# A change to a kernel

A Trainium2 kernel in Tile. Each change is traced through the code before it is run; then its result is given, and at the end why.

## The inputs

From the reference program:

~~~python
kernel_name = 'mk_gnn_preln_d1_gnn_r8_98e71b'
_drawn_inputs = setup_inputs
def setup_inputs(seed: int=0):
    np.random.seed(seed)
    _w = jnp.asarray
    def _rec_inputs():
        import jax
        import jax.numpy as jnp
        _gk = jax.random.key(seed)
        x = -0.0005121 + 1.001 * jax.random.normal(jax.random.fold_in(_gk, 1), (12500, 64), jnp.float32)
        _s = jax.random.randint(jax.random.fold_in(_gk, 2), (100000,), 0, 12500, jnp.int32)
        _d = jax.random.randint(jax.random.fold_in(_gk, 3), (100000,), 0, 12500, jnp.int32)
        _loop = jnp.arange(12500, dtype=jnp.int32)
        src = jnp.concatenate([_s, _d, _loop])
        dst = jnp.concatenate([_d, _s, _loop])
        _o = jnp.argsort(dst, stable=True)
        src = src[_o]
        dst = dst[_o]
        edge_weight1 = jax.random.uniform(jax.random.fold_in(_gk, 12), (212500, 1), jnp.float32, 0.0, 0.999999)
        return (x, src, dst, edge_weight1)
    x, src, dst, edge_weight1 = _rec_inputs()
    def _L0_gnn_setup():
        import jax, jax.numpy as jnp
        import numpy as np
        N_NODES = 6250
        N_EDGES = 100000
        NODE_NF = 64
        HIDDEN_NF = 128
        def _linear_params(key, fan_in, fan_out):
            kw, kb = jax.random.split(key)
            bound = 1.0 / np.sqrt(fan_in)
            W = jax.random.uniform(kw, (fan_in, fan_out), minval=-bound, maxval=bound, dtype=jnp.float32)
            b = jax.random.uniform(kb, (fan_out,), minval=-bound, maxval=bound, dtype=jnp.float32)
            return (W, b)
        key = jax.random.key(seed)
        ks = jax.random.split(key, 8)
        h = jax.random.normal(ks[0], (N_NODES, NODE_NF), dtype=jnp.float32)
        row = jax.random.randint(ks[1], (N_EDGES,), 0, N_NODES)
        col = jax.random.randint(ks[2], (N_EDGES,), 0, N_NODES)
        dist = jax.random.uniform(ks[3], (N_EDGES, 1), dtype=jnp.float32)
        eW1, eb1 = _linear_params(ks[4], 2 * NODE_NF + 1, HIDDEN_NF)
        eW2, eb2 = _linear_params(ks[5], HIDDEN_NF, HIDDEN_NF)
        nW1, nb1 = _linear_params(ks[6], HIDDEN_NF + NODE_NF, HIDDEN_NF)
        nW2, nb2 = _linear_params(ks[7], HIDDEN_NF, NODE_NF)
        return {'h': h, 'row': row, 'col': col, 'dist': dist, 'eW1': eW1, 'eb1': eb1, 'eW2': eW2, 'eb2': eb2, 'nW1': nW1, 'nb1': nb1, 'nW2': nW2, 'nb2': nb2}
    _L0_gnn_all = _L0_gnn_setup()
    _L0_gnn_in = {k: v for k, v in _L0_gnn_all.items() if k in ('eW1', 'eb1', 'eW2', 'eb2', 'nW1', 'nb1', 'nW2', 'nb2')}
    del _L0_gnn_all
    return {'x': x, 'src': src, 'dst': dst, 'edge_weight1': edge_weight1, 'L0_gnn_eW1': _L0_gnn_in['eW1'], 'L0_gnn_eb1': _L0_gnn_in['eb1'], 'L0_gnn_eW2': _L0_gnn_in['eW2'], 'L0_gnn_eb2': _L0_gnn_in['eb2'], 'L0_gnn_nW1': _L0_gnn_in['nW1'], 'L0_gnn_nb1': _L0_gnn_in['nb1'], 'L0_gnn_nW2': _L0_gnn_in['nW2'], 'L0_gnn_nb2': _L0_gnn_in['nb2']}
def setup_inputs(seed=0):
    import zlib
    import numpy as np
    out = dict(_drawn_inputs(seed))
    spreads = {}
    factors = {'edge_weight1': 43.543, 'L0_gnn_eb1': 2.706, 'L0_gnn_nb1': 4.602}
    for name, (base, spread) in spreads.items():
        noise = np.random.default_rng([zlib.crc32(name.encode()), seed]).standard_normal(out[name].shape)
        drawn = base * np.exp(spread * noise) if base else spread * noise
        out[name] = jnp.asarray(drawn.astype(out[name].dtype))
    for name, factor in factors.items():
        out[name] = (out[name] * factor).astype(out[name].dtype)
    return out
~~~

## The kernel

This version passes the check below. Parts that the changes do not touch are left out, as marked.

~~~python
# ... lines 1 to 3 stand in the diff
import concourse.tile as tile
from concourse import mybir
from concourse._compat import with_exitstack
from concourse.masks import make_identity
F32 = mybir.dt.float32
F16 = mybir.dt.float16
BF16 = mybir.dt.bfloat16
I32 = mybir.dt.int32
AF = mybir.ActivationFunctionType
OP = mybir.AluOpType
AX = mybir.AxisListType
PSUM = bass.MemoryType.PSUM
DRAM = bass.MemoryType.DRAM
P = 128
L = 125
WL = 30
STEP = 15
SPAN = 7 * STEP + WL
FRONT = 16
FEW = 12
NQR = 4
BLK = 1024
QR = BLK // NQR
TB = BLK // P
PAIR = 2 * BLK
BEYOND = 20
G = 4
W = 144
EPS = 1e-5
LEVELS = [(1, 18, 0), (1, 32, 0), (2, 58, 32), (2, 79, 96), (2, 101, 96), (2, 123, 96), (2, 145, 96), (2, 165, 128)]
LEVELS += [(1, 184, 0), (1, 194, 32), (1, 202, 96), (1, 208, 128)]
ENDS = [P * sum(n for n, _, _ in LEVELS[: w + 1]) for w in range(len(LEVELS))]
SURE = [end - spare for end, (_, _, spare) in zip(ENDS, LEVELS)]
# ... lines 37 to 43 stand in the diff
def rows_of(ap, parts):
    return bass.AP(tensor=ap.tensor, offset=ap.offset, ap=[[0, parts], [1, ap.shape[-1]]])
@with_exitstack
def tile_gnn(ctx: ExitStack, tc: tile.TileContext, x, src, dst, ew, eW1, eb1, eW2, eb2, nW1, nb1, nW2, nb2, out):
    nc = tc.nc
    N, D = x.shape
    H = eW2.shape[0]
    E = src.shape[0]
    assert D == 64 and H == P and N % L == 0
    NB = N // L
    assert NB % G == 0 and NB <= P
# ... lines 55 to 57 left out
    assert LEVELS[-1][1] == -(-E // BLK) and PAD < BLK and PAD % FEW == 0 and (-PAD) % QR >= FEW
    const = ctx.enter_context(tc.tile_pool(name="const", bufs=1))
    dram = ctx.enter_context(tc.tile_pool(name="dram", bufs=1, space=DRAM))
    q = dram.tile([(NB * CAP + 1) * P, W], F32, name="q")
    zeros = const.tile([ZP, P * G * W // ZP], F32, name="zeros")
    nc.gpsimd.memset(zeros, 0.0)
    quads = q[: NB * ROWS, :].rearrange("(b s) w -> b (s w)", s=G * ROWS)
    fills = [
        (w, B, r)
        for w, (_, _, spare) in enumerate(LEVELS)
        for r in range(SURE[w], ENDS[w], P)
        for B in range(0, NB // G, ZB)
    ]
    ready_at = {w: FILL0 + FILL_EACH * i + FILL_LATE for i, (w, _, _) in enumerate(fills)}
    filled = {w: [] for w in ready_at}
    def fill(w, B, r):
        part = quads[B : B + ZB, r * G * W : min(r + P, ENDS[w]) * G * W].rearrange("b (r n) -> r b n", r=ZP)
        i = nc.scalar.dma_start(part, zeros[:, None, : part.shape[-1]].to_broadcast(list(part.shape))).ins
        for group in ("rows", "loads"):
            tc.declare_no_dep(i, group=group, reason="rows of ranks that lie before the empty slots")
        tc.add_to_no_dep_group(f"fills{w}", i)
        filled[w].append(i.name)
    def rows16(dma, to, of):
        for part in (slice(0, 112), slice(112, L)):
            dma(to[part], of[part])
    CH = 12
    NE, EARLY = 16, 30
    x_rows = x.rearrange("(l b) d -> l b d", b=NB)
    ident = const.tile([P, P], F32, name="ident")
    make_identity(nc, ident)
    identb = const.tile([P, P], BF16, name="identb")
    nc.vector.tensor_copy(identb, ident)
# ... lines 90 to 95 left out
    nodes_i = const.tile([P, L], I32, name="nodes_i")
    nc.gpsimd.iota(nodes_i, pattern=[[1, L]], base=1, channel_multiplier=0)
# ... lines 98 to 101 left out
    nodes1 = const.tile([P, L], F32, name="nodes1")
    nc.vector.tensor_copy(nodes1, nodes_i)
    w1 = const.tile([P, 2, H], F32, name="w1")
    w1n = const.tile([P, H], F32, name="w1n")
    for a in range(2):
        half = slice(a * D, (a + 1) * D)
        nc.gpsimd.dma_start(w1[half, :, :], eW1[: 2 * D, :].rearrange("(s k) f -> k s f", s=2))
        nc.gpsimd.dma_start(w1n[half, :], nW1[:D, :])
# ... lines 110 to 113 left out
    w2 = const.tile([P, H], F32, name="w2")
    nc.gpsimd.dma_start(w2, eW2)
    w1g = const.tile([P, H], F32, name="w1g")
    nc.gpsimd.dma_start(w1g, nW1[D:, :])
# ... lines 118 to 120 left out
    nc.gpsimd.dma_start(nb1c, bass.AP(tensor=nb1.tensor, offset=nb1.offset, ap=[[1, P], [1, 1]]))
    b2r = const.tile([1, G, H], F32, name="b2r")
    nc.gpsimd.dma_start(b2r, bass.AP(tensor=eb2.tensor, offset=eb2.offset, ap=[[0, 1], [0, G], [1, H]]))
    eb2r = b2r[:, 0, :]
    nb2b = const.tile([P, D], F32, name="nb2b")
    nc.gpsimd.dma_start(nb2b, rows_of(nb2, P))
    same = const.tile([P, 1], F32, name="same")
# ... lines 128 to 131 left out
    nc.vector.scalar_tensor_tensor(same, plus, -32.0, part, op0=OP.mult, op1=OP.add)
    nc.vector.tensor_scalar(plus, same, float(WL + 1), None, op0=OP.is_equal)
    nc.vector.scalar_tensor_tensor(same, plus, -1e6, same, op0=OP.mult, op1=OP.add)
    ones = const.tile([1, P], F32, name="ones")
    nc.vector.memset(ones, 1.0)
    before = const.tile([P, P], BF16, name="before")
    nc.vector.tensor_scalar(before, ahead_i, 0.0, float(G), op0=OP.is_gt, op1=OP.mult)
    rest = const.tile([P, P], BF16, name="rest")
    nc.vector.tensor_scalar(rest, ahead_i, 0.5, float(G), op0=OP.is_lt, op1=OP.mult)
    early = const.tile([P, TB, TB], F32, name="early")
    nc.vector.tensor_scalar(early, early_i, 0.0, float(G), op0=OP.is_gt, op1=OP.mult)
    flag_i = const.tile([1, 1], I32, name="flag_i")
    bad = const.tile([P, 2], F32, name="bad")
    nc.vector.memset(bad, 0.0)
    ta = dram.tile([P * NB, H], F32, name="ta")
    tb = dram.tile([P * NB, H], F32, name="tb")
# ... lines 148 to 163 stand in the diff
    numbers = const.tile([P, NB, TB], BF16, name="numbers")
    nc.vector.tensor_copy(numbers, nodes1[:, :NB, None].to_broadcast([P, NB, TB]))
    locE = const.tile([P, 2 * TB, NP], F32, name="locE")
    offE = const.tile([P, 2 * TB, NP], F32, name="offE")
    base_i = const.tile([1, NP], I32, name="base_i")
    NW = 3
    wins = [const.tile([P, 2, 2, H], F32, name=f"win{i}") for i in range(NW)]
    for win in wins:
        nc.vector.memset(win, 0.0)
    def extra_rows(dma):
        dma(tb0[:FRONT], zeros[:FRONT, :H])
        for win in wins:
            for i, row in enumerate((eW1[2 * D : 2 * D + 1, :], eb1)):
                of = bass.AP(tensor=row.tensor, offset=row.offset, ap=[[0, 2], [0, 2], [1, H]])
                for a in range(2):
                    dma(win[a * 32 + WL + i :: 64, :, a, :], of)
    out_rows = out.rearrange("(l b) d -> l b d", b=NB)
    def nodes_in(B, sb):
        b = B * G
        xr = sb.tile([L, G, D], F32, name="xr")
        rows16(nc.sync.dma_start, xr, x_rows[:, b : b + G, :])
        nc.gpsimd.tensor_tensor(xr, xr, nb2b[:L, None, :].to_broadcast([L, G, D]), op=OP.add)
        zh = sb.tile([P, 2, G // 2, L], F32, name="zh")
        nc.sync.dma_start(zh, zd[:, B])
        return xr, zh
    def node_part(B, ps, sb, tag):
        b = B * G
        hr = sb.tile([P, G // 2, P], F32, name="hrn", tag="hr")
        nc.sync.dma_start(hr, hd[:, b // 2 : b // 2 + G // 2, :])
        for _ in range(6):
            yield
        z = [ps.tile([P, G // 2, L], F32, name="zp", tag=tag) for _ in range(2)]
        for a in range(2):
            half = slice(a * D, (a + 1) * D)
            nc.tensor.matmul(z[a], w1n[half, :], hr[half, :, :L], start=True, stop=True)
        zh = sb.tile([P, G, H], F32, name="zn", tag="got")
        zh = zh.rearrange("p b h -> p (b h)")[:, : G * L].rearrange("p (a i l) -> p a i l", a=2, l=L)
        for a in range(2):
            nc.scalar.copy(zh[:, a], z[a])
        yield
        nc.sync.dma_start(zd[:, B], zh)
        yield
    unsent = []
# ... lines 207 to 222 stand in the diff
        for t in range(G):
            nc.tensor.matmul(o[:, t, :], zs[:, t % 2, t // 2, :], w2n, start=True, stop=True)
        yield
        os_ = sb.tile([L, G, D], F32, name="os")
        nc.vector.tensor_tensor(os_, o, xr, op=OP.add)
        unsent.append((out_rows[:, b : b + G, :], os_))
    NQ = 4
# ... lines 230 to 247 stand in the diff
        sums = []
        blk, lists = {}, {}
        nblocks = -(-E // BLK)
        needed = [min(w for w, (_, end, _) in enumerate(LEVELS) if s < end) for s in range(nblocks)]
        def load_rows(s):
            if s < nblocks:
                p, g = s // 2, s % 2
                if g == 0:
                    bc = ld.tile([P, 2, QR], BF16, name="bc")
                    lists[p] = [bc, None]
                bc, _ = lists[p]
                if g == 0 or p == 0:
                    m = 1 if p == 0 else 2
                    r = dests[p, 0, g]
                    of = bass.AP(tensor=r.tensor, offset=r.offset, ap=[[2 * QR, NQR], [0, 32], [1, m * QR]])
                    nc.sync.dma_start(bc[:, g : g + m].rearrange("p g e -> p (g e)"), of)
                blk[s] = [bc[:, g]]
        def windows(p):
            table, front, end = (tb, FRONT, NB * P) if 2 * p >= EARLY else (tb0, 0, NE * P)
            if p == 0:
                table, end = tb0[: FRONT + G * P], G * P
            assert 2 * p < EARLY or len(done_b) == NB // G
            at = nc.sync.value_load(base_i[:, p : p + 1], min_val=front, max_val=FRONT + end - SPAN)
            for a in range(NQR):
                rows = table[bass.ds(at - front, SPAN), :]
                of = [[H, WL], [NQR * STEP * H, 2], [1, H]]
                of = bass.AP(tensor=rows.tensor, offset=rows.offset + a * STEP * H, ap=of)
                nc.sync.dma_start(wins[p % NW][a * 32 : a * 32 + WL, :, a % 2, :], of)
# ... lines 276 to 285 left out
        def weights(s):
            if s < nblocks:
# ... lines 288 to 291 left out
                if m == 2 or e0 + BLK <= E:
                    of = bass.AP(tensor=ew.tensor, offset=ew.offset + e0, ap=[[QR, NQR], [BLK, m], [1, QR]])
                    nc.sync.dma_start(lists[p][1][WL::32, g : g + m, :], of)
                else:
                    for a in range(NQR):
                        m = min(QR, E - e0 - a * QR)
                        if m > 0:
                            of = bass.AP(tensor=ew.tensor, offset=ew.offset + e0 + a * QR, ap=[[m, 1], [1, m]])
                            nc.sync.dma_start(pick[a * 32 + WL : a * 32 + WL + 1, :m], of)
        def count(s):
# ... lines 302 to 341 left out
            if g == 0:
                assert p in scaled
                both = bkB[:, p, :].rearrange("p (g t) -> p g t", g=2)
                wide = [P, 2, TB, TB]
# ... lines 346 to 357 left out
            to = top.tile([P, TB], I32, name="to")
# ... lines 359 to 363 left out
        def send(s):
            p, g = s // 2, s % 2
            assert p in scaled
            _, win, pick, to = blk.pop(s)
# ... lines 368 to 372 left out
            for t in range(2):
                for i, n_of in enumerate(halves):
                    if n_of[t]:
                        at = slice(64 * i, 64 * i + 64)
                        nc.tensor.matmul(
                            qps[i][:, t, : n_of[t]], pick[at, t * P : (t + 1) * P], win[at, : n_of[t]], start=True, stop=True
                        )
            parts = []
            for i, qp in enumerate(qps):
                qs = qsp.tile([P, 2, 2, W], F32, name="qs")
                same = [(slice(0, 2), 2)] if halves[i] == [2, 2] else [
                    (slice(t, t + 1), k) for t, k in enumerate(halves[i]) if k
                ]
                for ts, k in same:
                    nc.scalar.copy(qs[:, ts, :k, :H], qp[:, ts, :k, :])
                parts.append((i, same, qs))
            for i, same, qs in parts:
                places = locE[:, g * TB : (g + 1) * TB, p].rearrange("p (i a t) -> p i t a", a=2, i=2)
                for ts, k in same:
                    at = places[:, i, ts, :k]
                    nc.scalar.copy(qs[:, ts, :k, H:], at[:, :, :, None].to_broadcast(list(at.shape) + [W - H]))
                for a in range(2):
                    for t in range(2):
# ... lines 396 to 399 left out
                        ins = nc.gpsimd.indirect_dma_start(
                            out=q[:],
                            out_offset=bass.IndirectOffsetOnAxis(ap=to[:k, j : j + 1], axis=0),
                            in_=qs[:k, t, a, :],
                            in_offset=None,
                        ).ins
                        tc.declare_no_dep(ins, group="rows", reason="each edge has a row of its own")
                        tc.declare_no_dep(ins, group="loads", reason="loaded ranks were full before")
                        for w in filled:
                            if s < ready_at[w]:
                                tc.declare_no_dep(ins, group=f"fills{w}", reason="ranks before the empty slots")
                            for zeroed in filled[w] if s >= ready_at[w] else []:
                                tc.add_manual_dep(ins, zeroed, AFTER)
                        tc.add_to_no_dep_group("rows", ins)
                        tc.add_to_no_dep_group(f"rows{needed[s]}", ins)
                        last_rows[s] = ins
                yield
        last_rows = {}
        def send_all(s0, s1):
            for s in range(s0, s1):
                load(s + 2)
                i, rest = divmod(s - FILL0, FILL_EACH)
                if rest == 0 and 0 <= i < len(fills):
                    fill(*fills[i])
                for j, _ in enumerate(itertools.zip_longest(send(s), count(s + 1))):
# ... lines 425 to 457 stand in the diff
                if lap and not ndp and B <= LAST_KEPT:
                    a = kept[B] = lap[0].tile([P, G, H], F32, name=f"al{B}")
# ... lines 460 to 553 stand in the diff
            xs = xs[:, :n, :]
            wide = [P, n, D]
            mean = fp.tile([P, NE], F32, name="mean")[:, :n]
            nc.vector.tensor_reduce(mean, xs, AX.X, OP.add)
            nc.vector.tensor_scalar(mean, mean, 1.0 / D, None, op0=OP.mult)
            cen = fp1.tile([P, NE, D], F32, name="cen")[:, :n]
            nc.vector.tensor_tensor(cen, xs, mean[:, :, None].to_broadcast(wide), op=OP.subtract)
            if early:
# ... lines 562 to 571 left out
            nc.vector.scalar_tensor_tensor(xs, cen, 0.0, var[:, :, None].to_broadcast(wide), op0=OP.max, op1=OP.mult)
            yield
        def turned(xs, g):
            ht = mm.tile([P, G // 2, P], F32, name="ht", tag="mm")
            for i in range(G // 2):
                nc.tensor.transpose(
                    ht[:, i, :], xs[:, g + 2 * i : g + 2 * i + 2, :].rearrange("p j d -> p (j d)"), ident
                )
            hr = fp.tile([P, G // 2, P], F32, name="hr")
            nc.scalar.copy(hr, ht)
            return hr
        def first_rows(g):
# ... lines 584 to 590 stand in the diff
        def loaded(b0, n, xs):
            for part_ in (slice(0, 112), slice(112, L)):
                nc.sync.dma_start(xs[part_, :n, :], x_rows[part_, b0 : b0 + n, :])
            yield
        def normed(b0, n, xs):
            yield from norm(xs, n)
            yield
            ready.add(b0)
        def products(b0, g, xs):
            assert b0 in ready
            b = b0 + g
            hr = turned(xs, g)
            yield
            if b // G in FIRST_KEPT:
# ... lines 605 to 617 stand in the diff
            yield
        def turns(todo, width):
            todo, doing = [x if type(x) is tuple else (None, x) for x in todo], []
            while todo or doing:
                if todo and len(doing) < width and (todo[0][0] is None or todo[0][0] in ready):
                    doing.append(todo.pop(0)[1])
                for d in list(doing):
                    if next(d, 0) == 0:
                        doing.remove(d)
                    else:
                        yield
        def destinations():
# ... lines 630 to 632 left out
            nc.vector.tensor_scalar(lim, part[:NP], EARLY / 2 - 0.5, float((NB - NE) * P), op0=OP.is_gt, op1=OP.mult)
# ... lines 634 to 640 left out
            nc.scalar.copy(f, dstR)
            assert -(-LAST // QR) == 2 * NQR - 1
# ... lines 643 to 648 left out
            for g in range(2):
                nc.vector.tensor_tensor(
                    rowsD[:, :, g, :],
                    fv[:, NQR * g : NQR * (g + 1), :],
                    lo[:, NQR * g : NQR * (g + 1), None].to_broadcast([NP, NQR, QR]),
# ... lines 654 to 658 left out
            lot = mm.tile([1, NP], F32, name="lot", tag="mm")
            nc.tensor.transpose(lot, base, ident[:NP, :NP])
            nc.scalar.copy(base_i, lot)
            yield
        def by_edges():
            for k0 in range(0, 2 * TB, 4):
                tr = mm.tile([P, 4, NP], F32, name="tr", tag="mm")
                for k in range(4):
                    nc.tensor.transpose(tr[:, k, :], sf[:, (k0 + k) * P : (k0 + k + 1) * P], ident[:NP, :NP])
                nc.scalar.add(srcE[:, k0 : k0 + 4, :], tr, float(NB + 1))
                yield
        def sources(p0, p1):
            v, loc = srcE[:, :, p0:p1], locE[:, :, p0:p1]
            nc.vector.tensor_scalar(loc, v, 0.5 - NB / 2 - (NB + 1), 1.0 / NB, op0=OP.add, op1=OP.mult)
            nc.vector.tensor_scalar(loc, loc, float(3 * 2**22), None, op0=OP.add)
            nc.vector.tensor_scalar(loc, loc, -float(3 * 2**22), None, op0=OP.add)
            yield
            nc.vector.tensor_scalar(loc, loc, 1.0, None, op0=OP.add)
            nc.vector.scalar_tensor_tensor(bkE[:, :, p0:p1], loc, -float(NB), v, op0=OP.mult, op1=OP.add)
# ... lines 678 to 690 left out
        def scale(p0, p1):
# ... lines 692 to 697 left out
            nc.vector.scalar_tensor_tensor(offE[:, :, p0:p1], q4, float(ROWS * G - G), v, op0=OP.mult, op1=OP.add)
            scaled.update(range(p0, p1))
        def checks():
            ends = lp.tile([NP, 2, 2 * NQR], F32, name="ends")
            for i, (op, sign, limit) in enumerate(((OP.max, 1.0, WL - 0.5), (OP.min, -1.0, 0.5))):
# ... lines 703 to 708 left out
        def groups():
            starts = list(range(0, NB, CH))
            size = lambda b0: min(CH, NB - b0)
            of = [(b0, size(b0), xss[i % len(xss)]) for i, b0 in enumerate(starts)]
            todo = [loaded(*of[0]), loaded(*of[1]), normed(*of[0])]
            for i, b0 in enumerate(starts):
                if i + 2 < len(starts):
                    todo.append((b0, loaded(*of[i + 2])))
                todo += [(b0, products(b0, g, of[i][2])) for g in range(0, size(b0), G)]
                if i + 1 < len(starts):
                    todo.insert(len(todo) - size(b0) // G + 1, normed(*of[i + 1]))
# ... lines 720 to 725 stand in the diff
        fp1 = feeding.enter_context(tc.tile_pool(name="fp1", bufs=1, side="right"))
        xss = [fp1.tile([P, CH, D], F32, name=f"xs{i}") for i in range(3)]
        for xs in xss:
            nc.gpsimd.memset(xs, 0.0)
        with tc.tile_pool(name="lists", bufs=1, side="right") as lp:
            x0 = lp.tile([P, NE, D], F32, name="x0")
            x0_rows = x[: NE * P, :].rearrange("(j p) d -> p j d", p=P)
            nc.sync.dma_start(x0[:, :G, :], x0_rows[:, :G, :])
# ... lines 734 to 744 left out
            vec = lambda v, lo_, n, m: bass.AP(tensor=v.tensor, offset=v.offset + lo_, ap=[[m, n], [1, m]])
            for to, v, queue in ((dstR, dst, nc.scalar), (srcR, src, nc.sync)):
                for p0, p1 in ((0, 96), (96, NP - 1)):
                    queue.dma_start(to[p0:p1, :], vec(v, p0 * PAIR, p1 - p0, PAIR))
                queue.dma_start(to[NP - 1 : NP, :LAST], vec(v, (NP - 1) * PAIR, 1, LAST))
            last = bass.AP(tensor=dst.tensor, offset=dst.offset + E - FEW, ap=[[PAD, 1], [0, PAD // FEW], [1, FEW]])
            nc.scalar.dma_start(dstR[NP - 1 : NP, LAST:].rearrange("p (r e) -> p r e", e=FEW), last)
            root = lp.tile([1, 1], F32, name="root")
            nc.scalar.activation(root, ones[:, :1], AF.Sqrt)
# ... lines 754 to 757 left out
            next(near)
            next(places)
            list(near)
            next(table)
            next(places)
            nc.scalar.copy(sf[:, :BLK], srcR[:, :BLK])
            list(table)
            nc.scalar.copy(sf[:, BLK:], srcR[:, BLK:])
            list(places)
            load_rows(0)
            load_rows(1)
            next(far)
            list(by_edges())
            list(sources(0, FIRST))
            list(scale(0, FIRST))
            load(0)
            counting = count(0)
            next(counting)
            todo = groups()
            list(counting)
            load(1)
            for _ in range(2):
                list(todo.pop(0))
            sending = send_all(0, 2 * FIRST)
            feed = itertools.chain(far, *(first_rows(g) for g in range(G, NE, G)))
            for _ in range(2 * PIECES):
                next(sending)
                for _ in range(2):
                    next(feed, None)
            list(feed)
            windows(1)
            later = turns([node_part(B, mm, fp, "mm") for B in range(NB // G)], 3)
            feed = itertools.chain(sources(FIRST, NP), scale(FIRST, NP), checks(), turns(todo, 3), later)
            for _ in sending:
                for _ in range(4):
                    next(feed, None)
# ... lines 794 to 803 stand in the diff
        LEAD = 3 * PIECES
        total = PIECES * (nblocks - 2 * FIRST)
        goal_of = lambda w: min(PIECES * (LEVELS[w][1] - 2 * FIRST) + LEAD, total)
        for done in range(1, goal_of(0) + 1):
            next(pieces)
            for _ in range(3):
                next(feed, None)
        for i in range(NQ):
            fetch(i)
# ... lines 813 to 820 stand in the diff
            for s in turn:
                if s is None:
                    while len(marks) > 1 and at >= marks[1][0]:
                        marks.pop(0)
                    if len(marks) > 1:
                        (t0, n0), (t1, n1) = marks[:2]
                        goal = n0 + (n1 - n0) * (at + 1 - t0) / (t1 - t0)
                        while done + 1 <= goal + 0.001:
                            next(pieces, None)
                            done += 1
                    at += 1
                    for _ in range(2):
# ... lines 833 to 848 stand in the diff
                nc.vector.tensor_tensor(s, bad[:, 0:1], bad[:, 1:2], op=OP.add)
                nc.tensor.transpose(fp, s, ident)
# ... lines 851 to 859 stand in the diff
        general_sums(tc, N, E, NB, H, src, dst, ew, ta, tb, aggT, w1d, eb1b, w2, ident, ones, eb2r, part)
        with tc.tile_pool(name="fin", bufs=2) as fin, tc.tile_pool(name="fps", bufs=4, space=PSUM) as fps:
            for B in range(NB // G):
                for _ in nodes(B, *nodes_in(B, fin), fps, fin, "fps"):
                    pass
            send_out()
def general_sums(tc, N, E, NB, H, src, dst, ew, ta, tb, aggT, w1d, eb1b, w2, ident, ones, eb2r, part):
    nc = tc.nc
    NR = -(-(N + P) // P)
    ET = E // P
    with ExitStack() as ctx:
        gd = ctx.enter_context(tc.tile_pool(name="gd", bufs=1, space=DRAM))
        gc = ctx.enter_context(tc.tile_pool(name="gc", bufs=1))
        gw = ctx.enter_context(tc.tile_pool(name="gw", bufs=1))
        gp = ctx.enter_context(tc.tile_pool(name="gp", bufs=1, space=PSUM))
# ... lines 875 to 877 left out
        nc.sync.dma_start(
            sums.rearrange("(p r) d -> p r d", r=NR), zero[:, None, :].to_broadcast([P, NR, H])
# ... lines 880 to 882 left out
        before = gc.tile([P, P], F32, name="before")
        nc.vector.tensor_scalar(before, diff, 0.0, None, op0=OP.is_lt)
        spare = gc.tile([P, 1], F32, name="spare")
        nc.vector.tensor_scalar(spare, part, float(N), None, op0=OP.add)
        def tile_of(at, n):
            col = lambda v: v[bass.ds(at, n)].rearrange("(p o) -> p o", o=1)
# ... lines 889 to 893 left out
            nc.sync.dma_start(w[:n], ew[bass.ds(at, n), :])
# ... lines 895 to 897 left out
            for k, (idx, table) in enumerate(((si, ta[:]), (di, tb[:]))):
                got = gw.tile([P, H], F32, name=f"got{k}")
                nc.gpsimd.indirect_dma_start(
                    out=got[:n],
                    out_offset=None,
                    in_=table,
                    in_offset=bass.IndirectOffsetOnAxis(ap=idx[:n, :], axis=0),
                )
                nc.vector.tensor_tensor(pre[:n], pre[:n], got[:n], op=OP.add)
# ... lines 907 to 909 left out
            nc.tensor.transpose(srow[:n, :n], sf[:n].to_broadcast([n, n]), ident[:n, :n])
            same = gw.tile([P, P], F32, name="same")
# ... lines 912 to 916 left out
            to = gw.tile([P, 1], F32, name="gto")
# ... lines 918 to 921 left out
            pt = gp.tile([P, P], F32, name="gpt")
            nc.tensor.transpose(pt[:, :n], pre[:n], ident[:n, :n])
            e1 = gw.tile([P, P], F32, name="ge1")
            nc.scalar.activation(e1[:, :n], pt[:, :n], AF.Silu)
            p2 = gp.tile([P, H], F32, name="gp2")
            nc.tensor.matmul(p2[:n], ones[:, :n], eb2r, start=True, stop=False)
            nc.tensor.matmul(p2[:n], e1[:, :n], w2, start=False, stop=True)
            e2 = gw.tile([P, H], F32, name="ge2")
            nc.scalar.activation(e2[:n], p2[:n], AF.Silu)
            ps = gp.tile([P, H], F32, name="gps")
# ... lines 932 to 945 left out
        for b in range(NB):
            sb = gw.tile([L, H], F32, name="sb")
# ... lines 948 to 956 left out
def kernel(**inputs):
# ... lines 958 to 964 left out
    for name in _INS:
        a = _np.ascontiguousarray(inputs[name])
        arrays[f"in_{name}_dram"] = a
        args.append(nc.dram_tensor(f"in_{name}_dram", a.shape, _mybir.dt.from_np(a.dtype), kind="ExternalInput").ap())
    for i, (shape, dtype) in enumerate(_OUTS):
        dt = _mybir.dt.from_np(_np.dtype(dtype))
        args.append(nc.dram_tensor(f"out_{i}_dram", shape, dt, kind="ExternalOutput").ap())
# ... lines 972 to 975 left out
~~~

## The check

Each version is built for the chip and then run in the instruction-level simulator with its race detector on. The run must end, and the outputs must be finite and agree with the reference within bounds. A version can fail by a data race, a semaphore race, a deadlock, NaN or inf, wrong values, a read of memory that it has not written, or a refusal by the build. The simulator fills memory that was never written with NaN and refuses most reads of bytes that still belong to an earlier tile. Tile gives a tile its slot at its first write; tiles of one tag take their slots in the order in which the code first writes them, while other ready work may be reordered; a deadlock over slots is found when the kernel is built.

## Change 1, to the kernel above

~~~diff
--- before.py
+++ after.py
@@ -1,3 +1,4 @@
+import functools
 import itertools
 from contextlib import ExitStack
 import concourse.bass as bass
@@ -37,7 +38,7 @@
 ROWS = ENDS[-1]
 CAP = ROWS // P
 FIRST = 4
-FIRST_KEPT, LAST_KEPT = (0, 2, 5, 7, 10, 12, 15, 17, 20), 21
+FIRST_KEPT, LAST_KEPT = (), 13
 ZP, ZB = 96, 5
 FILL0, FILL_EACH, FILL_LATE = 22, 2, 8
 AFTER = mybir.DependencyInfo(mybir.DependencyClass.Sync, mybir.DependencyReason.DATA)
@@ -148,16 +149,14 @@
     dests = dram.tile([NP, NQR, 2, QR], BF16, name="dests")
     tb0 = dram.tile([FRONT + P * NE, H], F32, name="tb0")
     ta_buckets, tb_buckets = (t.rearrange("(l b) f -> l b f", b=NB) for t in (ta, tb))
-    def product(s, hr, ps, tag, to):
-        abs_ = []
+    def product(s, hr, ps, to):
+        ab = ps.tile([P, 2, 4 * H], F32, name="ab", tag="pt")
         for a in range(2):
             half = slice(a * D, (a + 1) * D)
-            ab = ps.tile([P, G // 2, H], F32, name="ab", tag=tag)
             for i in range(G // 2):
-                nc.tensor.matmul(ab[:, i], hr[half, i, :], w1[half, s, :], start=True, stop=True)
-            abs_.append(ab)
-        for a in range(2):
-            nc.scalar.copy(to.rearrange("l (i a) h -> l a i h", a=2)[:, a], abs_[a])
+                nc.tensor.matmul(ab[:, a, i * H : i * H + H], hr[half, i, :], w1[half, s, :], start=True, stop=True)
+        to = to.rearrange("l (i a) h -> l a i h", a=2)
+        nc.scalar.copy(to, ab[:, :, : G // 2 * H].rearrange("l a (i h) -> l a i h", h=H))
     hd = dram.tile([P, NB // 2, P], F32, name="hd")
     zd = dram.tile([P, NB // G, 2, G // 2, L], F32, name="zd")
     bkB = const.tile([P, NP, 2 * TB], BF16, name="bkB")
@@ -207,16 +206,15 @@
     def send_out():
         while unsent:
             rows16(nc.sync.dma_start, *unsent.pop(0))
-    def nodes(B, xr, zh, ps, sb, tag):
+    def nodes(B, xr, zh, ps, sb, tag, zb=None):
         b = B * G
         zs = sb.tile([P, 2, G // 2, L], F32, name="zs", bufs=3)
-        z = [ps.tile([P, G // 2, L], F32, name="z", tag=tag) for _ in range(2)]
+        z = zb if zb is not None else ps.tile([P, 2, G // 2, L], F32, name="z", tag=tag)
         for a in range(2):
-            nc.tensor.matmul(z[a], w1g, aggT[:, b + a : b + G : 2, :], start=True, stop=True)
+            nc.tensor.matmul(z[:, a], w1g, aggT[:, b + a : b + G : 2, :], start=True, stop=True)
         send_out()
         yield
-        for a in range(2):
-            nc.vector.tensor_tensor(zs[:, a], z[a], zh[:, a], op=OP.add)
+        nc.vector.tensor_tensor(zs, z, zh, op=OP.add)
         nc.scalar.activation(zs, zs, AF.Silu, bias=nb1c)
         yield
         o = ps.tile([L, G, D], F32, name="o", tag=tag)
@@ -230,18 +228,19 @@
     ld = ctx.enter_context(tc.tile_pool(name="ld", bufs=2))
     wk = ctx.enter_context(tc.tile_pool(name="wk", bufs=2))
     cnt = ctx.enter_context(tc.tile_pool(name="cnt", bufs=1))
-    qsp = ctx.enter_context(tc.tile_pool(name="qs", bufs=8))
     top = ctx.enter_context(tc.tile_pool(name="to", bufs=4))
     with ExitStack() as work:
-        mm = work.enter_context(tc.tile_pool(name="mm", bufs=4, space=PSUM))
-        p2p = work.enter_context(tc.tile_pool(name="p2", bufs=2, space=PSUM))
+        mm = work.enter_context(tc.tile_pool(name="mm", bufs=2, space=PSUM))
+        ptp = work.enter_context(tc.tile_pool(name="pt", bufs=1, space=PSUM))
+        p2p = work.enter_context(tc.tile_pool(name="p2", bufs=1, space=PSUM))
         sgp = work.enter_context(tc.tile_pool(name="sg", bufs=1, space=PSUM))
         work.enter_context(
             tc.manual_schedule(
                 engines={mybir.EngineType.PE, mybir.EngineType.DVE, mybir.EngineType.Activation, mybir.EngineType.SP}
             )
         )
-        full = sgp.tile([P, NB], F32, name="counts")
+        cb = sgp.tile([P, 4 * P], F32, name="counts")
+        full, zb = cb[:, :NB], cb[:, : G * L].rearrange("p (a i l) -> p a i l", a=2, l=L)
         nc.tensor.matmul(full, before, identb[:, :NB], start=True, stop=True)
         nc.vector.memset(full, -1.0)
         mine = cnt.tile([P, NB, TB], F32, name="mine")
@@ -425,33 +424,42 @@
                     pending[needed[s]] -= j == PIECES - 1
                     yield
         batches = [(w, B, n) for w, (n, _, _) in enumerate(LEVELS) for B in range(NB // G)]
-        steps = [(w, B, n, g) for w, B, n in batches for g in range(n)]
+        flat = [(w, B, n) for w, B, n in batches for _ in range(n)]
+        steps = [list(dict.fromkeys(flat[i : i + 2])) for i in range(0, len(flat), 2)]
+        assert all(sum(n for _, _, n in s) == 2 for s in steps)
+        U = 2 * G
         PIECES = 1 + TB // G
         pending = [needed.count(w) for w in range(len(LEVELS))]
         batch, st = {}, {}
-        most = max(n for _, _, n in batches)
-        def fetch(i):
-            if i >= len(batches):
+        def fetch(k):
+            if k >= len(steps):
                 return
-            c, B, n = batches[i]
+            qt = ld2.tile([P, U, W], F32, name="qt")
+            rows = [fetch_a(*x) for x in steps[k]]
+            for c, same in itertools.groupby(steps[k], lambda x: x[0]):
+                same = list(same)
+                _, B, n = same[0]
+                i, m = steps[k].index(same[0]), len(same)
+                at = q[B * G * ROWS + G * (ENDS[c] - n * P), :]
+                of = bass.AP(
+                    tensor=at.tensor, offset=at.offset, ap=[[G * n * W, P], [G * ROWS * W, m], [1, G * n * W]]
+                )
+                to = qt[:, i * G : (i + m * n) * G, :].rearrange("p (m j) w -> p m (j w)", m=m)
+                ins = nc.sync.dma_start(to, of).ins
+                for later in range(c + 1, len(LEVELS)):
+                    tc.declare_no_dep(ins, group=f"rows{later}", reason="these ranks were full before")
+                tc.add_manual_dep(ins, last_rows[LEVELS[c][1] - 1].name, AFTER)
+                tc.add_to_no_dep_group("loads", ins)
+            st[k] = {"qt": qt, "a": rows}
+        def fetch_a(c, B, n):
             assert not any(pending[: c + 1])
             while B not in done_a:
                 next(feed)
-            at = B * G * ROWS + G * (ENDS[c] - n * P)
-            qt = ld2.tile([P, G * most, W], F32, name="qt")
-            ins = nc.sync.dma_start(
-                qt[:, : G * n, :].rearrange("p j w -> p (j w)"),
-                q[at : at + G * n * P, :].rearrange("(p j) w -> p (j w)", p=P),
-            ).ins
-            for later in range(c + 1, len(LEVELS)):
-                tc.declare_no_dep(ins, group=f"rows{later}", reason="these ranks were full before")
-            tc.add_manual_dep(ins, last_rows[LEVELS[c][1] - 1].name, AFTER)
-            tc.add_to_no_dep_group("loads", ins)
             if c == len(LEVELS) - 1 and not ndp:
                 kept.clear()
                 keeping.close()
                 holding.close()
-                for name, bufs in (("nd_in", NQ + 5), ("nd", 2), ("al", NQ)):
+                for name, bufs in (("nd_in", 8), ("nd", 2), ("al", 6)):
                     ndp.append(work.enter_context(tc.tile_pool(name=name, bufs=bufs, side="right")))
             a = kept.get(B)
             if a is None:
@@ -460,94 +468,114 @@
                 elif ndp:
                     a = ndp[2].tile([P, G, H], F32, name="a_last")
                 else:
-                    a = ld2.tile([P, G, H], F32, name="a", bufs=NQ - 1)
+                    a = ld2.tile([P, G, H], F32, name="a", bufs=NQ)
                 nc.sync.dma_start(a, ta_buckets[:, B * G : B * G + G])
-            batch[c, B] = [qt, a, None]
-            if c == len(LEVELS) - 1:
-                node_in[B] = nodes_in(B, ndp[0])
+            return a
         def of(k):
-            c, B, n, g = steps[k]
-            return batch[c, B], [((g * G + t) % n * G + (g * G + t) // n, (g * G + t) // n) for t in range(G)]
+            n = steps[k][0][2]
+            return st[k]["qt"], st[k]["a"], [(u % n * G + u // n, u // n) for u in range(U)]
         def s_lr(k):
-            (qt, _, _), tiles = of(k)
+            qt, _, tiles = of(k)
             loc = qt.rearrange("p j w -> p (j w)").bitcast(BF16)
-            lr = mm.tile([P, G, P], F32, name="lr", tag="mm")
-            for t, (j, _) in enumerate(tiles):
+            lr = mm.tile([P, U, P], BF16, name="lr", tag="mm")
+            for u, (j, _) in enumerate(tiles):
                 at = 2 * (j * W + H) + 1
-                nc.tensor.matmul(lr[:L, t, :], loc[:, at : at + 1].to_broadcast([P, L]), identb, start=True, stop=True)
-            st[k] = {"lr": lr}
+                nc.tensor.transpose(lr[:L, u, :], loc[:, at : at + 1].to_broadcast([P, L]), identb)
+            st[k]["lr"] = lr
         def s_one_t(k):
-            oneT = wk.tile([L, G, P], F32, name="oneT")
+            oneT = sw.tile([L, U, P], F32, name="oneT")
             nc.vector.tensor_scalar(oneT, st[k].pop("lr")[:L], part1[:L, :], None, op0=OP.is_equal)
             st[k]["oneT"] = oneT
         def s_pt(k):
-            (qt, a, _), tiles = of(k)
+            qt, a, tiles = of(k)
             oneT = st[k].pop("oneT")
-            pt = mm.tile([P, G, P], F32, name="pt", tag="mm")
-            for t, (j, _) in enumerate(tiles):
+            pt = ptp.tile([P, U, P], F32, name="pt")
+            for u, (j, _) in enumerate(tiles):
                 nc.tensor.matmul(
-                    pt[:, t, :], qt[:, j, :H], ident, is_transpose=True, start=t == 0, stop=False, skip_group_check=True
+                    pt[:, u, :], qt[:, j, :H], ident, is_transpose=True, start=u % G == 0, stop=False,
+                    skip_group_check=True,
                 )
-            for b, same in itertools.groupby(range(G), lambda t: tiles[t][1]):
+            for b, same in itertools.groupby(range(U), lambda u: tiles[u][1]):
                 same = list(same)
                 cols = slice(same[0], same[-1] + 1)
                 nc.tensor.matmul(
-                    pt[:, cols, :], a[:L, b, :], oneT[:, cols, :], start=False, stop=True, skip_group_check=True
+                    pt[:, cols, :], a[b // G][:L, b % G, :], oneT[:, cols, :], start=False, stop=True,
+                    skip_group_check=True,
                 )
-            e1 = wk.tile([P, G, P], F32, name="e1")
+            e1 = sw.tile([P, U, P], F32, name="e1")
             nc.scalar.activation(e1, pt, AF.Silu)
             st[k]["e1"] = e1
         def s_one(k):
-            (qt, _, _), tiles = of(k)
-            c, B, n, g = steps[k]
-            wide = [P, G // n, n, L]
-            loc = qt[:, : G * n, H : H + 1].rearrange("p (j b) w -> p b j w", b=G)
-            one = wk.tile([P, G, L], F32, name="one")
+            qt, _, _ = of(k)
+            n = steps[k][0][2]
+            wide = [P, U // n, n, L]
+            loc = qt[:, :, H : H + 1].rearrange("p (j b) w -> p b j w", j=n)
+            one = sw.tile([P, U, L], F32, name="one")
             nc.vector.tensor_tensor(
                 one.rearrange("p (b j) l -> p b j l", j=n),
                 nodes1[:, None, None, :].to_broadcast(wide),
-                loc[:, tiles[0][1] : tiles[0][1] + G // n].to_broadcast(wide),
+                loc.to_broadcast(wide),
                 op=OP.is_equal,
             )
             st[k]["one"] = one
-            if g == n - 1:
-                fetch(c * (NB // G) + B + NQ)
+            fetch(k + NQ)
+            for c, B, _ in steps[k]:
+                if c == len(LEVELS) - 1:
+                    node_in[B] = nodes_in(B, ndp[0])
         def s_bias(k):
-            p2 = p2p.tile([P, G, H], F32, name="p2")
-            nc.scalar.copy(p2, b2f)
+            p2 = p2p.tile([P, U, H], F32, name="p2")
+            nc.scalar.copy(
+                p2.rearrange("p (i g) h -> p i (g h)", i=2),
+                b2f.rearrange("p g h -> p (g h)")[:, None, :].to_broadcast([P, 2, G * H]),
+            )
             st[k]["p2"] = p2
         def s_p2(k):
             e1, p2 = st[k].pop("e1"), st[k].pop("p2")
-            for t in range(G):
+            for u in range(U):
                 nc.tensor.matmul(
-                    p2[:, t, :], e1[:, t, :], w2, start=False, stop=t == G - 1, skip_group_check=True
+                    p2[:, u, :], e1[:, u, :], w2, start=False, stop=u % G == G - 1, skip_group_check=True
                 )
-            e2 = wk.tile([P, G, H], F32, name="e2")
+            e2 = sw.tile([P, U, H], F32, name="e2")
             nc.scalar.activation(e2, p2, AF.Silu)
             st[k]["e2"] = e2
-        def s_seg(k):
-            c, B, n, g = steps[k]
-            item, tiles = of(k)
-            if g == 0:
-                item[2] = sgp.tile([P, G, L], F32, name="seg")
-            e2, one = st[k].pop("e2"), st[k].pop("one")
-            for t, (j, b) in enumerate(tiles):
-                nc.tensor.matmul(item[2][:, b, :], e2[:, t, :], one[:, t, :], start=j < G, stop=j >= G * (n - 1))
-        def s_add(k):
-            c, B, n, g = steps[k]
-            if g < n - 1:
+        def s_seg(half, k):
+            e2, one, n = st[k]["e2"], st[k]["one"], steps[k][0][2]
+            if half == 0 or n == 1:
+                st[k]["seg"] = sgp.tile([P, G, L], F32, name="seg")
+            for u in range(half * G, half * G + G):
+                b, j = u // n % G, u % n
+                nc.tensor.matmul(
+                    st[k]["seg"][:, b, :], e2[:, u, :], one[:, u, :], start=j == 0, stop=j == n - 1
+                )
+        def s_add(half, k):
+            n = steps[k][0][2]
+            if half < n - 1:
                 return
+            c, B, _ = steps[k][half if n == 1 else 0]
             v = aggT[:, B * G : B * G + G, :]
-            seg = batch.pop((c, B))[2]
+            seg = st[k].pop("seg")
             if c == 0:
                 nc.vector.tensor_copy(v, seg)
             else:
                 nc.vector.tensor_tensor(v, v, seg, op=OP.add)
             if c == len(LEVELS) - 1:
-                tails.append(nodes(B, *node_in.pop(B), mm, ndp[1], "mm"))
-        tails, node_in = [], {}
+                tails.append(B)
+            if half == 1:
+                st.pop(k)
+        def tick():
+            for t in list(going):
+                t[1] += 1
+                if next(t[0], 0) == 0:
+                    going.remove(t)
+            if tails and all(i > 2 for _, i in going):
+                B = tails.pop(0)
+                going.append([nodes(B, *node_in.pop(B), mm, ndp[1], "mm", zb), 1])
+                next(going[-1][0])
+        tails, going, node_in = [], [], {}
+        add, seg = (lambda half: functools.partial(s_add, half)), (lambda half: functools.partial(s_seg, half))
         turn = [
-            (s_pt, 1), (s_add, -2), (s_one_t, 2), None, (s_bias, 1), (s_p2, 0), (s_one, 0), None, (s_seg, -1), None, (s_lr, 3), None,
+            (s_pt, 1), (s_one_t, 2), (add(1), -2), (s_one, 0), None, None, (s_p2, 0), (s_bias, 1), None,
+            (seg(0), -1), None, (add(0), -1), None, (seg(1), -1), None, (s_lr, 3),
         ]
         hooks = sum(1 for s in turn if s is None)
         def norm(xs, n, early=False):
@@ -584,7 +612,7 @@
             hr = turned(x0, g)
             yield
             got = fp.tile([P, G, H], F32, name="got")
-            product(1, hr, mm, "mm", got)
+            product(1, hr, ptp, got)
             yield
             nc.scalar.dma_start(tb0[FRONT:].rearrange("(j p) f -> p j f", p=P)[:, g : g + G, :], got)
             yield
@@ -605,13 +633,13 @@
                 rows_a = kept[b // G] = eap.tile([P, G, H], F32, name=f"ae{b // G}")
             else:
                 rows_a = fp.tile([P, G, H], F32, name="rows_a")
-            product(0, hr, mm, "mm", rows_a)
+            product(0, hr, ptp, rows_a)
             nc.sync.dma_start(hd[:, b // 2 : (b + G) // 2, :], hr)
             yield
             nc.sync.dma_start(ta_buckets[:, b : b + G, :], rows_a)
             done_a.append(b // G)
             got = fp.tile([P, G, H], F32, name="got")
-            product(1, hr, mm, "mm", got)
+            product(1, hr, ptp, got)
             yield
             nc.sync.dma_start(tb_buckets[:, b : b + G, :], got)
             done_b.append(b // G)
@@ -720,6 +748,7 @@
             return todo
         done_a, done_b, ready, scaled = [], [], set(), set()
         holding, keeping, kept = ExitStack(), ExitStack(), {}
+        qsp = holding.enter_context(tc.tile_pool(name="qs", bufs=8, side="right"))
         eap = holding.enter_context(tc.tile_pool(name="ea", bufs=1, side="right"))
         feeding = ExitStack()
         fp = feeding.enter_context(tc.tile_pool(name="fp", bufs=3, side="right"))
@@ -794,10 +823,11 @@
         aggp = ctx.enter_context(tc.tile_pool(name="aggp", bufs=1))
         aggT = aggp.tile([P, NB, L], F32, name="aggT")
         b2f = aggp.tile([P, G, H], F32, name="b2f")
-        for _ in range(2):
-            p2 = p2p.tile([P, G, H], F32, name="p2")
-            nc.tensor.matmul(p2, ones, b2r, start=True, stop=True)
-            nc.scalar.copy(b2f, p2)
+        p2 = p2p.tile([P, 2, G, H], F32, name="p2")
+        for i in range(2):
+            nc.tensor.matmul(p2[:, i], ones, b2r, start=True, stop=True)
+        nc.scalar.copy(b2f, p2[:, 0])
+        sw = work.enter_context(tc.tile_pool(name="sw", bufs=2))
         ld2 = work.enter_context(tc.tile_pool(name="ld2", bufs=NQ))
         ndp, lap = [], []
         pieces = send_all(2 * FIRST, nblocks)
@@ -813,8 +843,7 @@
         first = -3
         marks = [(0, goal_of(0))]
         for w in range(1, len(LEVELS)):
-            start = w * (NB // G) - NQ
-            by = sum(x[2] for x in batches[: start + 1]) - 2
+            by = sum(n for _, _, n in batches[: w * (NB // G)]) // 2 - NQ - 0.5
             marks.append((hooks * (by - first), goal_of(w)))
         at = 0
         for k in range(first, len(steps) + 2):
@@ -833,16 +862,12 @@
                         if not lap and next(feed, 0) == 0:
                             feeding.close()
                             lap.append(keeping.enter_context(tc.tile_pool(name="la", bufs=1, side="right")))
-                    if tails:
-                        both = tails[at % 2 :: 2][:1] if len(tails) > 1 else tails[:1] * (at % 2)
-                        for t in both:
-                            if next(t, 0) == 0:
-                                tails.remove(t)
+                    tick()
                 else:
                     f, ahead = s
                     if 0 <= k + ahead < len(steps):
                         f(k + ahead)
-            if k == len(steps) - 8:
+            if k == len(steps) - 4:
                 assert done == total
                 fp = mm.tile([1, P], F32, name="fp", tag="mm")
                 s = cnt.tile([P, 1], F32, name="s")
@@ -851,9 +876,8 @@
                 m = cnt.tile([1, 1], F32, name="m")
                 nc.vector.tensor_reduce(m, fp, AX.X, OP.max)
                 nc.vector.tensor_copy(flag_i, m)
-        for t in tails:
-            for _ in t:
-                pass
+        while tails or going:
+            tick()
         send_out()
     flag = nc.values_load(flag_i[0:1, 0:1], min_val=0, max_val=1000)
     with tc.If(flag > 0):
~~~

### Trace

1. Diff in order.
   - `FIRST_KEPT` becomes empty and `LAST_KEPT` 13.
   - `product` uses one two-bank tile `ab` in tag `pt`.
   - `nodes` takes an optional `zb`.
   - PSUM pools become mm 2, pt 1, p2 1, sg 1. `counts` becomes a full bank shared with `zb`.
   - `steps` become pairs of 4-tile units. `fetch` fills `qt` for one step and `fetch_a` loads one `a` per batch.
   - `lr` becomes BF16 transposes. `pt`, `p2`, `e1`, `e2`, `one` and `oneT` become 8 wide, the SBUF ones in pool `sw`.
   - `seg` and `add` run in halves; `tick` drives the tails.
   - `qs` moves to the right side. `b2f` setup uses one tile; `marks` and the final drain change.

2. PSUM total. `mm`: the largest printed tile is `lr`, 8·128·2 = 2048 B, so 2 banks. `pt` and `ab` are 4096 B, 2 banks. `p2` takes 2. `counts` and `seg` take 1 each. The sum is 8 of 8. The declaration of `qps` is left out.

3. `product`: do two row tiles write one bank? `a=0` reads partitions 0–63 and writes `ab[:, 0]`; `a=1` reads 64–127 and writes `ab[:, 1]`. The last dimension is `4 * H` = 512 fp32, one whole bank, so they stay apart. The copy takes 256 columns of each bank as [P,2,2,128], matching `to`.

4. `nodes` with `zb`: `z[:, a]` is 250 columns, both in one bank. Each is a single matmul with start, which clears bits and not data, as the Trainium skill's PSUM page states. `tick` starts a new node only when `all(i > 2 ...)`, after the DVE add at count 2 has been issued. The `fps` path allocates [P,2,2,L], 2000 B. Both fit.

5. Steps. Levels 0–1 give 50 units, so 25 steps; levels 2–7 give 150 steps; levels 8–11 give 50. Total 225. Step 0 is batches (0,0),(0,1). Step 12 is (0,24),(1,0): `groupby` on c issues two DMAs with i = 0 and 1, m = 1. Step 25 is (2,0) alone, n=2. Step 224 is (11,23),(11,24).

6. Tile indices. For n=1, u gives j=u, b=u, and `a[b // G]` selects the batch. For n=2, j = 0,4,1,5,2,6,3,7 and b = u//2. `s_one` views (j b) with j=n, giving position b·n+j = u. `s_seg` half 0 covers b 0–1 and half 1 covers b 2–3 for n=2; for n=1 each half has its own `seg`. `s_add` returns for half 0 when n=2. Indices agree.

7. BF16 `lr`: values are 0..125, exact in bf16. Output starts at u·256 B, 128 even elements, so each pair fills an aligned word. The data is the stationary operand and the output dtype equals the input's. DVE reads `[:L]`, exactly what was written.

8. `p2` seeding: ACT writes the bias and matmuls use `start=False`, so the bits must be set. `nc.tensor.matmul(p2[:, i], ones, b2r, start=True, stop=True)` covers all 512 columns of both banks of the only slot, and no later printed `p2` matmul clears them. In `pt`, `start=u % G == 0` opens each bank separately. Both hold.

9. `marks`: there are 6 hooks per iteration. For w=1, by = 12−4−0.5 = 7.5, t = 6·10.5 = 63. Step 12 is fetched in `s_one(8)`, with 66 hooks done. For w=11, t = 1263 and step 212 is fetched at 1266. The `pending` assertion is met.

10. The slots of `a`. Do the prefetched `a` tiles fit? `a = ld2.tile([P, G, H], F32, name="a", bufs=NQ)` gives 4 slots. `kept` is empty at the start, since `FIRST_KEPT` is `()` and `lap` is `[]`, and `ndp` is `[]`. `fetch(0)` writes B 0,1; `fetch(1)` B 2,3; `fetch(2)` B 4,5; `fetch(3)` B 6,7. Eight tiles are written before the turn loop through four slots. B 4 needs B 0's slot, released by `s_pt(0)`; B 6 needs B 2's, released by `s_pt(1)`. The old code kept batches 0 and 2, so only two of its first four loads used these slots.

11. Does that wait merely delay? The loads go through `nc.sync.dma_start(a, ...)`, and SP is among the `manual_schedule` engines, so later SP work stays behind them. `s_pt(0)` stands at the start of iteration −1 and `s_pt(1)` at the start of iteration 0. The direct chain is sound: `lr(2)` needs `qt(2)`, behind `s_pt(0)`, at the end of iteration −1. `lr(3)` needs `qt(3)`, behind `s_pt(1)`, at the end of iteration 0. Neither closes a loop.

12. Other PE work before `s_pt(1)`. Iterations −3, −2 and −1 have 18 hooks. goal_of(0) = 3·10+9 = 39, goal_of(1) = 3·24+9 = 81, so by hook 18 the goal is 39 + 42·18/63 = 51. Pieces 40–51 are blocks s = 21..24. At piece 39, `load(22)` has been issued. `load(23)` is at piece 40 and `load(24)` at piece 43, both after `fetch(3)` on SP. Pieces 49–51 run `send(24)`, whose matmuls read `win` and `pick` of pair 12 before `s_pt(1)` on PE.

13. Does `load(24)` issue pair 12's window? The body of `load` is left out. `windows` uses `nc.sync`. The explicit `windows(1)` comes after `load(2)` and `load(3)`, and `tb0` is not complete before, so loading one pair ahead from `load(2)` would not fit. A window loaded in its own block's `load` is the likely reading. Then SP waits at B 6 for `s_pt(1)`, PE waits in `send(24)` for the window behind B 6, and `s_pt(1)` is behind `send(24)`.

14. A second route is printed. Each hook takes two `feed` steps, 36 in these iterations. `node_part` issues `nc.sync.dma_start(hr, ...)`, yields six times, then runs PE matmuls on `hr`. About 72+117 feed steps precede the fetches, roughly past the products, so node parts are likely in flight, three at a time. One started in the first rounds after `fetch(3)` reaches its matmul within 12 rounds, before `s_pt(1)`, with its `hr` DMA behind B 6. The exact phase depends on omitted yields.

15. Remaining places. `e2` and `one` with two buffers: the seg halves of k−1 precede the k+1 writes. `seg` with one buffer: `add(0)` precedes `seg(1)`, and `add(1)` precedes the next `seg(0)`. `nd_in` 8 covers four steps. Pool `sw` takes about 32 KiB against 16 KiB freed in `wk` and 18 KiB of kept tiles; the total cannot be formed.

16. Weighing. Arithmetic, bits, indices and banks hold. The weak place is eight `a` loads through four slots on the in-order SP queue, with SP-fed PE work placed before the releasing `s_pt(1)`. The forecast is a slot deadlock found at build; doubt remains because `load` and some yields are unseen.

Verdict before the run: it deadlocks (chance of passing: 27 in 100).

### Result

The version deadlocked.

~~~text
DeadlockException: Deadlock detected!
Tile a_2416 (needed by I-2417, InstDMACopy from kernel.py::472) is waiting for a slot of tag 'a' (without tag= or offset=, a tile's tag is its name) of pool 'ld2' (bufs=4); all of that tag's slots are held by a_2404, a_2406, a_2410, a_2412.
If the tiles on a line above must be live at the same time, raise bufs= for their tag or give some of them another tag.
  line 996, in kernel: with _tile.TileContext(nc) as tc:
~~~

## Trying a fix

Step 10 found it: a_2404, a_2406, a_2410 and a_2412 are likely batches 0 to 3 and hold the four slots; a_2416 is likely B 4 in `fetch(2)`, already stuck before step 13's B 6. A repair must load each step's `a` only after `s_pt` two steps back.

~~~diff
--- before.py
+++ after.py
@@ -436,8 +436,8 @@
                 return
             qt = ld2.tile([P, U, W], F32, name="qt")
-            rows = [fetch_a(*x) for x in steps[k]]
             for c, same in itertools.groupby(steps[k], lambda x: x[0]):
                 same = list(same)
                 _, B, n = same[0]
+                assert not any(pending[: c + 1])
                 i, m = steps[k].index(same[0]), len(same)
                 at = q[B * G * ROWS + G * (ENDS[c] - n * P), :]
@@ -451,5 +451,7 @@
                 tc.add_manual_dep(ins, last_rows[LEVELS[c][1] - 1].name, AFTER)
                 tc.add_to_no_dep_group("loads", ins)
-            st[k] = {"qt": qt, "a": rows}
+            st[k] = {"qt": qt}
+        def s_a(k):
+            st[k]["a"] = [fetch_a(*x) for x in steps[k]]
         def fetch_a(c, B, n):
             assert not any(pending[: c + 1])
@@ -575,5 +577,5 @@
         add, seg = (lambda half: functools.partial(s_add, half)), (lambda half: functools.partial(s_seg, half))
         turn = [
-            (s_pt, 1), (s_one_t, 2), (add(1), -2), (s_one, 0), None, None, (s_p2, 0), (s_bias, 1), None,
+            (s_pt, 1), (s_a, 3), (s_one_t, 2), (add(1), -2), (s_one, 0), None, None, (s_p2, 0), (s_bias, 1), None,
             (seg(0), -1), None, (add(0), -1), None, (seg(1), -1), None, (s_lr, 3),
         ]
~~~

`s_a(j)` follows `s_pt(j - 2)` and precedes `s_lr(j)` and `s_pt(j)`, so at most steps j-1 and j hold tiles: four at two per step, which is `bufs=NQ`. Every slot wait then points backwards in the code, in the steady state too, and no SBUF is added. The pools of the last level open one iteration later, at `s_a(212)`, before `s_one(212)`. The risk left is a hidden fault in space or in another tag. Chance of passing: 77 in 100.

The patched version passed the check.

The pass confirms the late load as a cure in the simulator; the patched version was not run on a chip. It cures the fault and keeps the change, but asks for `a` one iteration later in the loop and gives up the prefetch before it. "A repair must load" is false: `bufs=2 * NQ` would also give the eight first tiles slots, if SBUF has room. The added assertion was not tested alone.

## Why change 1 failed

The rule is Tile's: a first write waits for a slot of its tag, and on a manually scheduled queue everything behind it waits too. It decides the case because the releasing reader, `s_pt(0)`, stands twelve hooks after the stuck load. Those hooks hold sends, counts and 24 feed steps; an SP load issued in them lies behind the stuck one, while any PE work on it that these hooks also issue lies ahead of `s_pt(0)`. Which load closes the cycle the message does not name; a block's load is likely.

The kernel that passed first prefetched only batches 0 to 3, with 0 and 2 in `kept`: two tiles for three slots.

On a chip. The build stops while the instructions are being ordered, so no program exists and nothing reaches a chip.

The trace in hindsight. Step 10 decided it: eight `a` tiles through four slots, against two slot users before. The place was then put one step late. Step 13, "SP waits at B 6 for `s_pt(1)`", is false: the pending tile is the fifth, batch 4, which waits for `s_pt(0)`. Block 24's send, named in steps 12 and 13, cannot hold that wait, since by hook 12 the goal is 39 + 42·12/63 = 47, inside block 23. Step 16 repeats the slip. Step 14's "behind B 6" is true of the order on SP, but that load is already held at batch 4, so only the hooks before `s_pt(0)` count for it. Steps 13 and 14 rested on the omitted body of `load` and unseen yields. The result settles that a cycle exists, not which load closes it. The pass of the patched version, which adds no tile, settles step 15's open space sum.

To carry over. When a prefetch loop on an in-order, manually scheduled queue starts taking more tiles per trip or loses its kept tiles, count the tiles written before the first reader against `bufs`. At the first excess tile, list what the releasing reader's engine must do earlier that is fed from the same queue.
